# A change to a kernel

A Trainium2 kernel in Tile for eight cores. Each change is traced through the code before it is run; then its result is given, and at the end why.

## The reference

~~~python
import numpy as np
import jax
import jax.numpy as jnp
def _softmax(x, axis=-1):
    return jax.nn.softmax(x, axis=axis)
def _gelu(x):
    return jax.nn.gelu(x, approximate=True)
def _silu(x):
    return jax.nn.silu(x)
def _sigmoid(x):
    return jax.nn.sigmoid(x)
def _layernorm(x, axis=-1, eps=1e-05):
    m = jnp.mean(x, axis=axis, keepdims=True)
    v = jnp.var(x, axis=axis, keepdims=True)
    return (x - m) / jnp.sqrt(v + eps)
def _scatter_add(tgt, idx, src, axis=0):
    return tgt.at[idx].add(src)
def _segment_sum(src, seg, n):
    return jax.ops.segment_sum(src, seg, n)
kernel_name = 'mk_xattn_ffn_d1_seqx_r8_776fa1'
def setup_float32(seed: int=0):
    np.random.seed(seed)
    _w = jnp.asarray
    def _rec_inputs():
        import jax
        import jax.numpy as jnp
        _rk = jax.random.key(0)
        x = 7.22e-05 + 1 * jax.random.normal(jax.random.fold_in(_rk, 1), (16, 128, 256), jnp.float32)
        _lenS = 128 - jax.random.randint(jax.random.fold_in(_rk, 7), (16,), 0, max(1, 128 // 4) + 1, jnp.int32)
        _lenS2 = 128 - jax.random.randint(jax.random.fold_in(_rk, 8), (16,), 0, max(1, 128 // 4) + 1, jnp.int32)
        _ctx_512P = jax.random.normal(jax.random.fold_in(_rk, 11), (16, 16, 64), jnp.float32)
        _ctx_512c = jax.random.dirichlet(jax.random.fold_in(_rk, 511), 0.3 * jnp.ones((16,), jnp.float32), (16, 128))
        _ctx_512t = jnp.einsum('bsk,bkd->bsd', _ctx_512c, _ctx_512P)
        _ctx_512t = _ctx_512t * jax.lax.rsqrt(jnp.mean(jnp.square(_ctx_512t)) + 1e-12) * 0.953939
        ctx_512 = -0.000514642 + 1.00011 * (_ctx_512t + 0.3 * jax.random.normal(jax.random.fold_in(_rk, 611), (16, 128, 64), jnp.float32))
        return (x, ctx_512)
    x, ctx_512 = _rec_inputs()
    def _L0_xattn_setup():
        import jax, jax.numpy as jnp
        import numpy as np
        import math
        NUM_Q_HEADS = 32
        NUM_KV_HEADS = 8
        key = jax.random.key(0)
        k1, k2, k3 = jax.random.split(key, 3)
        B, S, E = (2, 256, 256)
        kv_E = NUM_KV_HEADS * (E // NUM_Q_HEADS)
        q = jax.random.normal(k1, (B, S, E), dtype=jnp.float32)
        k = jax.random.normal(k2, (B, S, kv_E), dtype=jnp.float32)
        v = jax.random.normal(k3, (B, S, kv_E), dtype=jnp.float32)
        return {'q': q, 'k': k, 'v': v}
    _L0_xattn_all = _L0_xattn_setup()
    _L0_xattn_in = {k: v for k, v in _L0_xattn_all.items() if k in ()}
    del _L0_xattn_all
    def _L0_ffn_setup():
        import jax, jax.numpy as jnp
        import numpy as np
        NUM_ACT = 2
        key = jax.random.key(0)
        k1, k2, k3, k4, k5 = jax.random.split(key, 5)
        B, S, D, I, E = (4, 64, 256, 512, 8)
        x = jax.random.normal(k1, (B, S, D), dtype=jnp.float32)
        gate_w = jax.random.normal(k2, (E, D), dtype=jnp.float32) * 0.02
        w1 = jax.random.normal(k3, (E, I, D), dtype=jnp.float32) * 0.02
        w2 = jax.random.normal(k4, (E, D, I), dtype=jnp.float32) * 0.02
        w3 = jax.random.normal(k5, (E, I, D), dtype=jnp.float32) * 0.02
        return {'x': x, 'gate_w': gate_w, 'w1': w1, 'w2': w2, 'w3': w3}
    _L0_ffn_all = _L0_ffn_setup()
    _L0_ffn_in = {k: v for k, v in _L0_ffn_all.items() if k in ('gate_w', 'w1', 'w2', 'w3')}
    del _L0_ffn_all
    return {'x': x, 'ctx_512': ctx_512, 'L0_ffn_gate_w': _L0_ffn_in['gate_w'], 'L0_ffn_w1': _L0_ffn_in['w1'], 'L0_ffn_w2': _L0_ffn_in['w2'], 'L0_ffn_w3': _L0_ffn_in['w3']}
def reference_float32(x, ctx_512, L0_ffn_gate_w, L0_ffn_w1, L0_ffn_w2, L0_ffn_w3):
    import jax
    import jax.numpy as jnp
    def _L0_xattn_ref(q, k, v):
        import jax, jax.numpy as jnp
        import numpy as np
        import math
        NUM_Q_HEADS = 32
        NUM_KV_HEADS = 8
        B, S, E = q.shape
        H, KV = (NUM_Q_HEADS, NUM_KV_HEADS)
        D = E // H
        G = H // KV
        scale = math.sqrt(D)
        qh = q.reshape(B, S, KV, G, D).transpose(0, 2, 3, 1, 4)
        kh = k.reshape(B, S, KV, D).transpose(0, 2, 1, 3)
        vh = v.reshape(B, S, KV, D).transpose(0, 2, 1, 3)
        scores = jnp.einsum('bkgsd,bktd->bkgst', qh, kh) / scale
        weights = jax.nn.softmax(scores, axis=-1)
        out = jnp.einsum('bkgst,bktd->bkgsd', weights, vh)
        return out.transpose(0, 3, 1, 2, 4).reshape(B, S, E)
    def _L0_ffn_ref(x, gate_w, w1, w2, w3):
        import jax, jax.numpy as jnp
        import numpy as np
        NUM_ACT = 2
        B, S, D = x.shape
        xt = x.reshape(-1, D)
        scores = jnp.einsum('ti,ei->te', xt, gate_w)
        probs = jax.nn.softmax(scores, axis=-1)
        expert_weights, expert_indices = jax.lax.top_k(probs, NUM_ACT)
        expert_weights = expert_weights / expert_weights.sum(axis=-1, keepdims=True)
        x1 = jax.nn.silu(jnp.einsum('ti,eoi->teo', xt, w1))
        x3 = jnp.einsum('ti,eoi->teo', xt, w3)
        expert_outs_all = jnp.einsum('teo,eio->tei', x1 * x3, w2)
        sel = jnp.take_along_axis(expert_outs_all, expert_indices[:, :, None], axis=1)
        out = jnp.einsum('tai,ta->ti', sel, expert_weights)
        return out.reshape(B, S, D)
    x = x + _L0_xattn_ref(_layernorm(x, axis=-1), ctx_512, ctx_512)
    x = x + _L0_ffn_ref(_layernorm(x, axis=-1), L0_ffn_gate_w, L0_ffn_w1, L0_ffn_w2, L0_ffn_w3)
    return x
_drawn_inputs = setup_float32
def setup_float32(seed=0):
    import zlib
    import numpy as np
    out = dict(_drawn_inputs(seed))
    spreads = {}
    factors = {'L0_ffn_gate_w': 5.254, 'L0_ffn_w1': 4.615, 'L0_ffn_w2': 4.568, 'L0_ffn_w3': 4.567}
    for name, (base, spread) in spreads.items():
        noise = np.random.default_rng([zlib.crc32(name.encode()), seed]).standard_normal(out[name].shape)
        drawn = base * np.exp(spread * noise) if base else spread * noise
        out[name] = jnp.asarray(drawn.astype(out[name].dtype))
    for name, factor in factors.items():
        out[name] = (out[name] * factor).astype(out[name].dtype)
    return out
def setup_inputs():
    return {k: jnp.asarray(v).astype(jnp.bfloat16) for k, v in setup_float32(0).items()}
def reference(**inputs):
    out = reference_float32(**{k: v.astype(jnp.float32) for k, v in inputs.items()})
    return jax.tree.map(lambda v: v.astype(jnp.bfloat16), out)
~~~

## The kernel

This version passes the check below.

~~~python
from contextlib import ExitStack
import numpy as np
import ml_dtypes
from concourse import bass, mybir
AF = mybir.ActivationFunctionType
OP = mybir.AluOpType
AX = mybir.AxisListType
F32 = mybir.dt.float32
F16 = mybir.dt.float16
I32 = mybir.dt.int32
BF = mybir.dt.bfloat16
PSUM = bass.MemoryType.PSUM
R8 = ("core_a", "core_b", "hbm")
SCALE = float(1.0 / np.sqrt(8.0))
K2MAX = 198.0
def input_shard_spec():
    return {
        "x": (R8, None, None),
        "ctx_512": (R8, None, None),
        "L0_ffn_w1": (R8, None, None),
        "L0_ffn_w2": (R8, None, None),
        "L0_ffn_w3": (R8, None, None),
    }
def slow_path(tc, S):
    nc = tc.nc
    V, A, T, G = nc.vector, nc.scalar, nc.tensor, nc.gpsimd
    xs, cs, idf, gT, wall = S["xs"], S["cs"], S["idf"], S["gT"], S["wall"]
    with tc.tile_pool(name="sl", bufs=1) as sl, tc.tile_pool(name="sps", bufs=1, space=PSUM) as sp:
        q = sl.tile([128, 2, 256], F32, name="sq")
        kf = sl.tile([128, 2, 64], F32, name="skf")
        o = sl.tile([128, 2, 256], F32, name="so")
        mv = sl.tile([128, 2, 2], F32, name="smv")
        st = sl.tile([128, 6], F32, name="sst")
        r = sl.tile([128, 2], F32, name="sr")
        x1 = sl.tile([128, 2, 256], F32, name="sx1")
        xT = sl.tile([128, 2, 2, 128], BF, name="sxT")
        xT32 = sl.tile([128, 2, 2, 128], F32, name="sxT32")
        gt = sl.tile([128, 2, 8], F32, name="sgt")
        def ln(dst, src):
            for b in range(2):
                V.bn_stats(st[:], src[:, b, :])
                V.bn_aggr(mv[:, b, :], st[:])
            V.tensor_scalar(r[:], mv[:, :, 1], 1e-5, None, OP.add)
            for b in range(2):
                G.tensor_tensor(r[:, b:b + 1], r[:, b:b + 1], S["mh"], OP.pow)
            for b in range(2):
                V.tensor_scalar(dst[:, b, :], src[:, b, :], mv[:, b, 0:1], r[:, b:b + 1], OP.subtract, OP.mult)
        ln(q, xs)
        V.tensor_copy(kf[:], cs[:])
        qt = sl.tile([8, 5, 128], F32, name="sqt")
        mx = sl.tile([128, 4], F32, name="smx")
        pe = sl.tile([128, 4, 128], F32, name="spe")
        pt = sl.tile([128, 4, 128], F32, name="spt")
        sm = sl.tile([128, 4], F32, name="ssm")
        xk = sl.tile([128, 40], F32, name="sxk")
        ov = sl.tile([128, 32], F32, name="sov")
        ps5 = sp.tile([8, 4, 128], F32, name="sps5")
        ps6 = sp.tile([8, 128], F32, name="sps6")
        pss = sp.tile([128, 4, 128], F32, name="spss")
        pso = sp.tile([128, 4, 8], F32, name="spso")
        for b in range(2):
            with tc.For_i(0, 8, 1) as kh:
                V.tensor_copy(xk[:, 0:32], q[:, b, bass.ds(kh * 32, 32)])
                V.tensor_copy(xk[:, 32:40], kf[:, b, bass.ds(kh * 8, 8)])
                for g in range(4):
                    T.transpose(ps5[:, g, :], xk[:, g * 8:g * 8 + 8], idf)
                T.transpose(ps6[:], xk[:, 32:40], idf)
                V.tensor_copy(qt[:, 0:4, :], ps5[:])
                V.tensor_copy(qt[:, 4, :], ps6[:])
                for g in range(4):
                    T.matmul(pss[:, g, :], qt[:, g, :], qt[:, 4, :], start=True, stop=True)
                V.reduce_max(mx[:], pss[:], axis=AX.X)
                V.tensor_tensor(pe[:], pss[:], mx[:].unsqueeze(2).to_broadcast([128, 4, 128]), OP.subtract)
                A.activation(pe[:], pe[:], AF.Exp, scale=SCALE)
                V.reduce_sum(sm[:], pe[:], axis=AX.X)
                V.reciprocal(sm[:], sm[:])
                for g in range(4):
                    T.transpose(pss[:, g, :], pe[:, g, :], idf)
                V.tensor_copy(pt[:], pss[:])
                for g in range(4):
                    T.matmul(pso[:, g, :], pt[:, g, :], xk[:, 32:40], start=True, stop=True)
                V.tensor_tensor(ov[:].rearrange("p (g d) -> p g d", d=8), pso[:],
                                sm[:].unsqueeze(2).to_broadcast([128, 4, 8]), OP.mult)
                V.tensor_copy(o[:, b, bass.ds(kh * 32, 32)], ov[:])
        V.tensor_tensor(x1[:], o[:], xs[:], OP.add)
        ln(q, x1)
        tp = sp.tile([128, 2, 128], F32, name="stp")
        lg = sp.tile([128, 8], F32, name="slg")
        m8 = sl.tile([128, 8], F32, name="sm8")
        ex = sl.tile([128, 8], F32, name="sex")
        dn = sl.tile([128, 1], F32, name="sdn")
        for b in range(2):
            for k in range(2):
                T.transpose(tp[:, k, :], q[:, b, k * 128:(k + 1) * 128], idf)
            V.tensor_copy(xT32[:, :, b, :], tp[:])
            V.tensor_copy(xT[:, :, b, :], tp[:])
            for k in range(2):
                T.matmul(lg[:], xT32[:, k, b, :], gT[:, k, :], start=(k == 0), stop=(k == 1))
            V.max(m8[:], lg[:])
            V.tensor_scalar(ex[:], lg[:], m8[:, 0:1], None, OP.subtract)
            A.activation(ex[:], ex[:], AF.Exp)
            V.scalar_tensor_tensor(gt[:, b, :], lg[:], m8[:, 1:2], ex[:], OP.is_ge, OP.mult)
            V.reduce_sum(dn[:], gt[:, b, :], axis=AX.X)
            V.reciprocal(dn[:], dn[:])
            V.tensor_scalar(gt[:, b, :], gt[:, b, :], dn[:], None, OP.mult)
        we = sl.tile([128, 4, 768], BF, name="swe")
        ge = sl.tile([128, 2], F32, name="sge")
        s1 = sl.tile([128, 256], BF, name="ss1")
        hT = sl.tile([128, 4, 256], BF, name="shT")
        h13 = sp.tile([128, 2, 256], F32, name="sh13")
        yp = sp.tile([128, 2, 256], F32, name="syp")
        with tc.For_i(0, 8, 1) as e:
            for c in range(4):
                V.tensor_copy(we[:, c, :], wall[c][:, bass.ds(e, 1), :].rearrange("p o f -> p (o f)"))
            V.tensor_copy(ge[:], gt[:, :, bass.ds(e, 1)].rearrange("p b o -> p (b o)"))
            for c in range(4):
                for j in range(2):
                    for k in range(2):
                        T.matmul(h13[:, j, :], we[:, c, (j * 2 + k) * 128:(j * 2 + k + 1) * 128],
                                 xT[:, k].rearrange("p b t -> p (b t)"), start=(k == 0), stop=(k == 1))
                A.activation(s1[:], h13[:, 0, :], AF.Silu)
                V.tensor_tensor(hT[:, c, :], h13[:, 1, :], s1[:], OP.mult)
            for b in range(2):
                for c in range(4):
                    T.matmul(yp[:, b, :], hT[:, c, b * 128:(b + 1) * 128], we[:, c, 512:768], start=(c == 0), stop=(c == 3))
                V.scalar_tensor_tensor(x1[:, b, :], yp[:, b, :], ge[:, b:b + 1], x1[:, b, :], OP.mult, OP.add)
        for b in range(2):
            V.tensor_copy(S["ob"][b][:], x1[:, b, :])
def kernel(tc, ins, outs):
    nc = tc.nc
    x, ctx, gate = ins["x"], ins["ctx_512"], ins["L0_ffn_gate_w"]
    w1, w2, w3 = ins["L0_ffn_w1"], ins["L0_ffn_w2"], ins["L0_ffn_w3"]
    out = outs[0]
    V, A, T, G = nc.vector, nc.scalar, nc.tensor, nc.gpsimd
    ET = mybir.EngineType
    eye = np.eye(128, dtype=np.float32)
    up = np.triu(np.ones((128, 128), np.float32))
    one = np.ones((128, 128), np.float32)
    iot = np.tile(np.arange(1, 129, dtype=np.float32)[None], (128, 1))
    gm = np.zeros((128, 4), np.float32)
    for p in range(128):
        gm[p, (p // 8) % 4] = 1.0
    ca_d = nc.inline_tensor(eye.astype(np.float16), name="c_a")
    cs_d = nc.inline_tensor(np.concatenate([gm, np.full((128, 1), -0.5, np.float32), np.full((128, 1), np.e, np.float32), eye[:, 0:8]], 1).copy(), name="c_s")
    cb_d = nc.inline_tensor(np.concatenate([eye, up, one, iot], 1).astype(ml_dtypes.bfloat16), name="c_b")
    cf_d = nc.inline_tensor(eye.copy(), name="c_f")
    with tc.tile_pool(name="sb", bufs=1) as sb, tc.tile_pool(name="wk", bufs=2) as wk:
        cs = sb.tile([128, 2, 64], BF, name="cs")
        xs = sb.tile([128, 2, 256], BF, name="xs")
        cm4 = sb.tile([128, 14], F32, name="cm4")
        idh = sb.tile([128, 128], F16, name="idh")
        gw = sb.tile([8, 256], BF, name="gw")
        w1n = sb.tile([128, 4, 256], BF, name="w1n")
        w3n = sb.tile([128, 4, 256], BF, name="w3n")
        w2n = sb.tile([128, 2, 512], BF, name="w2n")
        cb = sb.tile([128, 512], BF, name="cb")
        cf = sb.tile([128, 128], F32, name="cf")
        nc.sync.dma_start(out=xs[:], in_=x.rearrange("b p d -> p b d"))
        nc.scalar.dma_start(out=cs[:], in_=ctx.rearrange("b p d -> p b d"))
        nc.sync.dma_start(out=idh[:], in_=ca_d[:])
        nc.scalar.dma_start(out=cm4[:], in_=cs_d[:])
        nc.sync.dma_start(out=cb[:], in_=cb_d[:])
        nc.sync.dma_start(out=w1n[:], in_=w1.rearrange("e (c p) d -> p (e c) d", p=128))
        nc.sync.dma_start(out=w3n[:], in_=w3.rearrange("e (c p) d -> p (e c) d", p=128))
        nc.sync.dma_start(out=w2n[:], in_=w2.rearrange("e (c p) i -> p (e c) i", p=128))
        nc.sync.dma_start(out=gw[:], in_=gate[:, :])
        nc.sync.dma_start(out=cf[:], in_=cf_d[:])
        idb, upt, ones, iota = cb[:, 0:128], cb[:, 128:256], cb[:, 256:384], cb[:, 384:512]
        mhe = sb.tile([128, 2], F32, name="mhe")
        idf, mh, ebase, id8 = cf[:], mhe[:, 0:1], mhe[:, 1:2], cm4[0:8, 6:14]
        G.memset(mhe[:, 0:1], -0.5)
        G.memset(mhe[:, 1:2], float(np.e))
        wmine = [sb.tile([128, 768], BF, name=f"wmine{c}") for c in range(4)]
        wall = [sb.tile([128, 8, 768], BF, name=f"wall{c}") for c in range(4)]
        qT = [sb.tile([128, 2, 128], F16, name=f"qT{b}") for b in range(2)]
        kpad = [[sb.tile([128, 4, 128], F16, name=f"kpad{b}{h}") for h in range(2)] for b in range(2)]
        va = sb.tile([128, 2, 8, 9], BF, name="va")
        gT = sb.tile([128, 2, 8], F32, name="gT")
        x1 = sb.tile([128, 2, 256], F32, name="x1")
        xn = [sb.tile([128, 256], BF, name=f"xn{b}") for b in range(2)]
        mk = [sb.tile([128, 8], BF, name=f"mk{b}") for b in range(2)]
        gb = [sb.tile([128, 8], BF, name=f"gb{b}") for b in range(2)]
        P = [sb.tile([128, 8, 128], BF, name=f"P{b}") for b in range(2)]
        ST = [sb.tile([128, 8, 128], BF, name=f"ST{b}") for b in range(2)]
        xg = [sb.tile([128, 2, 256], BF, name=f"xg{h}") for h in range(4)]
        gsl = sb.tile([128, 8], F32, name="gsl")
        ob = [sb.tile([128, 256], BF, name=f"ob{b}") for b in range(2)]
        flag = sb.tile([128, 1], F32, name="flag")
        flags = sb.tile([128, 8, 1], F32, name="flags")
        redo = sb.tile([1, 1], I32, name="redo")
        cnti = sb.tile([1, 9], I32, name="cnti")
        warm = sb.tile([128, 512], BF, name="warm")
        lgh = [sb.tile([128, 8], F32, name=f"lgh{b}") for b in range(2)]
        m8 = [sb.tile([128, 8], F32, name=f"m8{b}") for b in range(2)]
        r2 = [sb.tile([128, 1], F32, name=f"r2{b}") for b in range(2)]
        mv2 = [sb.tile([128, 2], F32, name=f"mv2{b}") for b in range(2)]
        st2 = [sb.tile([128, 2, 6], F32, name=f"st2{b}") for b in range(2)]
        kmx = sb.tile([1, 1], F32, name="kmx")
        V.memset(warm[:], 0.0)
        G.memset(va[:], 1.0)
        G.memset(flag[:], 0.0)
        G.memset(cnti[:], 1)
        ged = sb.tile([128, 2], F32, name="ged")
        def gates_a(b):
            d = wk.tile([128, 1], F32, name="gd")
            V.tensor_scalar(d[:], m8[b][:, 1:2], m8[b][:, 0:1], r2[b][:], OP.subtract, OP.mult)
            G.tensor_tensor(ged[:, b:b + 1], ebase, d[:], OP.pow)
        def gates_b():
            g1 = wk.tile([128, 2], F32, name="gg1")
            g2 = wk.tile([128, 2], F32, name="gg2")
            t = [wk.tile([128, 8], F32, name="gt") for b in range(2)]
            return [
                lambda: V.tensor_scalar(g1[:], ged[:], 1.0, None, OP.add),
                lambda: V.reciprocal(g1[:], g1[:]),
                lambda: V.tensor_tensor(g2[:], ged[:], g1[:], OP.mult),
                lambda: V.tensor_tensor(g1[:], g1[:], g2[:], OP.subtract),
                lambda: [V.tensor_scalar(t[b][:], lgh[b][:], m8[b][:, 0:1], g1[:, b:b + 1], OP.is_ge, OP.mult) for b in range(2)],
                lambda: [V.scalar_tensor_tensor(gb[b][:], mk[b][:], g2[:, b:b + 1], t[b][:], OP.mult, OP.add) for b in range(2)],
            ]
        with tc.tile_pool(name="ps_tr", bufs=1, space=PSUM) as ptr, \
             tc.tile_pool(name="ps_av", bufs=2, space=PSUM) as pav, \
             tc.manual_schedule(engines={ET.PE, ET.Activation, ET.DVE, ET.Pool}):
            cst = ExitStack()
            cc = cst.enter_context(tc.collective(replica_groups=[list(range(8))], shared_outs=[w[:] for w in wall], sems=4))
            sct = ExitStack()
            psc = sct.enter_context(tc.tile_pool(name="ps_sc", bufs=2, space=PSUM))
            sm = ptr.tile([128, 512], F32, name="sm")
            nc.scalar.preload_act_table(AF.Exp)
            def dummy(n, dst, w=240, o=144):
                for _ in range(n):
                    T.matmul(dst[:, o:o + w], warm[:, 0:128], warm[:, 0:w], start=True, stop=True)
            dummy(7, sm, 512, 0)
            def w_tr(c):
                tp = w_tr13(c)
                w_tr2(c, tp)
                return tp
            def w_tr13(c):
                tp = ptr.tile([128, 768], BF, name="tr")
                for wi, wn in ((0, w1n), (1, w3n)):
                    for k in range(2):
                        T.transpose(tp[:, (wi * 2 + k) * 128:(wi * 2 + k + 1) * 128], wn[:, c, k * 128:(k + 1) * 128], idb)
                return tp
            def w_tr2(c, tp):
                for k in range(2):
                    T.transpose(tp[:, 512 + k * 128:640 + k * 128], w2n[:, k, c * 128:(c + 1) * 128], idb)
            def w_send(c, tp, eng):
                (A.copy if eng is A else V.tensor_copy)(wmine[c][:], tp[:])
                return cc.remote_dma_broadcast_einops(wall[c][:], wmine[c][:], remote_sem=cc.sems[c], repeat="R p f -> S p R f")
            csr = cs[:].rearrange("p b (k d) -> p b k d", d=8)
            kd = [wk.tile([128, 8, 4, 8], F16, name="kd") for b in range(2)]
            mv = [wk.tile([128, 2], F32, name="mv") for b in range(2)]
            rs1 = [wk.tile([128, 1], F32, name="rs1") for b in range(2)]
            kps, qps = {}, {}
            def kdup(b):
                V.tensor_copy(kd[b][:], csr[:, b].unsqueeze(2).to_broadcast([128, 8, 4, 8]))
            def ktr(b):
                for hf in range(2):
                    if b:
                        kps[b, hf] = sm[:].bitcast(F16)[:, hf * 128:hf * 128 + 128]
                    else:
                        kps[b, hf] = pav.tile([128, 128], F16, name="ops")[:]
                    T.transpose(kps[b, hf], kd[b][:, hf * 4:(hf + 1) * 4, :, :].rearrange("p k s d -> p (k s d)"), idh[:])
            def kmul(b, hf, gs, act=False):
                for g in gs:
                    if act:
                        A.activation(kpad[b][hf][:, g], kps[b, hf], AF.Copy, scale=cm4[:, g:g + 1])
                    else:
                        V.tensor_scalar(kpad[b][hf][:, g], kps[b, hf], cm4[:, g:g + 1], None, OP.mult)
            def qtr(b, pool, nm, copy):
                qps = pool.tile([128, 2, 128], F16, name=nm)
                for hf in range(2):
                    T.transpose(qps[:, hf, :], q[b][:, hf * 128:(hf + 1) * 128], idh[:])
                copy(qT[b][:], qps[:])
            scs, pts, opss = {}, {}, {}
            def qk(i):
                b, hf, rp = i // 4, (i // 2) % 2, i % 2
                sc = scs[i] = psc.tile([128, 2, 512], F32, name="sc")
                for g in range(4):
                    for rr in range(2):
                        r = rp * 2 + rr
                        T.matmul(sc[:, rr, g * 128:(g + 1) * 128],
                                 kpad[b][hf][32 * r:32 * r + 32, g, :],
                                 qT[b][32 * r:32 * r + 32, hf, :],
                                 start=True, stop=True, tile_position=(32 * r, 0))
            def ex(i):
                pts[i] = wk.tile([128, 2, 512], BF, name="pT", bufs=4)
                A.activation(pts[i][:], scs[i][:], AF.Exp, scale=SCALE)
            def new_ops(h):
                if h not in opss:
                    opss[h] = pav.tile([128, 512], F32, name="ops")
                return opss[h]
            def o9(h):
                return opss[h][:, 0:144].rearrange("p (h d) -> p h d", d=9)
            def av(i):
                b, hf, rp = i // 4, (i // 2) % 2, i % 2
                new_ops(i // 2)
                ops = o9(i // 2)
                for rr in range(2):
                    kh = rp * 2 + rr
                    for g in range(4):
                        T.matmul(ops[:, kh * 4 + g, :], pts[i][:, rr, g * 128:(g + 1) * 128], va[:, b, hf * 4 + kh, :], start=True, stop=True)
            xts = {}
            def half_ops(h):
                b, hf = h // 2, h % 2
                ops = o9(h)
                rs = wk.tile([128, 16], F32, name="rs")
                o = wk.tile([128, 16, 8], F32, name="o")
                xh = x1[:, b, hf * 128:(hf + 1) * 128]
                return [
                    lambda: V.reciprocal(rs[:], ops[:, 0:16, 8]),
                    lambda: V.tensor_tensor(o[:], ops[:, 0:16, 0:8], rs[:].unsqueeze(2).to_broadcast([128, 16, 8]), OP.mult),
                    lambda: V.tensor_tensor(xh, o[:].rearrange("p h d -> p (h d)"), xs[:, b, hf * 128:(hf + 1) * 128], OP.add),
                    lambda: V.bn_stats(st2[b][:, hf, :], xh),
                ]
            def half_a(h):
                for f in half_ops(h):
                    f()
            def half_t(h, copy, xps=None):
                b, hf = h // 2, h % 2
                xps = sm[:, 0:128] if xps is None else xps
                T.transpose(xps, x1[:, b, hf * 128:(hf + 1) * 128], idf)
                xts[h] = wk.tile([128, 128], F32, name="xT")
                copy(xts[h][:], xps)
            lg1 = sm[:, 400:408]
            def half_l(h):
                if h == 3:
                    T.matmul(lg1, xts[h][:], gT[:, 1, :], start=False, stop=True)
                else:
                    T.matmul(sm[:, 384 + 8 * h:392 + 8 * h], xts[h][:], gT[:, h % 2, :], start=True, stop=h < 2)
            def half_s(h):
                b, hf = h // 2, h % 2
                lg = sm[:, 384 + 8 * h:392 + 8 * h]
                if hf == 0:
                    V.tensor_copy(lgh[b][:], lg)
                else:
                    V.tensor_tensor(lgh[b][:], lgh[b][:], lg, OP.add)
            ve2s, nmr = {}, {}
            def ln2_a(b):
                V.bn_aggr(mv2[b][:], st2[b][:].rearrange("p h s -> p (h s)"))
            def ln2_b(b):
                ve2s[b] = wk.tile([128, 1], F32, name="ve2")
                V.tensor_scalar(ve2s[b][:], mv2[b][:, 1:2], 1e-5, None, OP.add)
                G.tensor_tensor(r2[b][:], ve2s[b][:], mh, OP.pow)
            def xnorm_a(b):
                nmr[b] = wk.tile([128, 1], F32, name="nmr")
                V.tensor_scalar(nmr[b][:], mv2[b][:, 0:1], -1.0, r2[b][:], OP.mult, OP.mult)
            def xnorm_b(b):
                A.activation(xn[b][:], x1[:, b, :], AF.Identity, scale=r2[b][:], bias=nmr[b][:])
            def top2_a(b):
                V.max(m8[b][:], lg1 if b else lgh[b][:])
            def top2_b(b):
                V.tensor_scalar(mk[b][:], lg1 if b else lgh[b][:], m8[b][:, 1:2], None, OP.is_ge)
            pos = {}
            def cums(b):
                cums_a(b)
                cums_b(b)
            def cums_b(b):
                cps = sm[:, 416 + 8 * b:424 + 8 * b]
                pos[b] = wk.tile([128, 8], F32, name="pos")
                V.tensor_tensor(pos[b][:], cps, mk[b][:], OP.mult)
            def cums_a(b):
                cps = sm[:, 416 + 8 * b:424 + 8 * b]
                if b:
                    T.matmul(cps, ones, mk[0][:], start=True, stop=False)
                T.matmul(cps, upt, mk[b][:], start=(b == 0), stop=True)
            def hot(b, e0, e1, eng=V):
                for e in range(e0, e1):
                    eng.tensor_scalar(P[b][:, e, :], iota, pos[b][:, e:e + 1], None, OP.is_equal)
            st = [wk.tile([128, 6], F32, name="st") for b in range(2)]
            ve = [wk.tile([128, 1], F32, name="ve") for b in range(2)]
            q = [wk.tile([128, 256], F16, name="q") for b in range(2)]
            V.bn_stats(st[0][:], xs[:, 0, :])
            V.bn_aggr(mv[0][:], st[0][:])
            V.tensor_scalar(ve[0][:], mv[0][:, 1:2], 1e-5, None, OP.add)
            G.tensor_tensor(rs1[0][:], ve[0][:], mh, OP.pow)
            kdup(0)
            ktr(0)
            dummy(2, sm)
            V.tensor_scalar(q[0][:], xs[:, 0, :], mv[0][:, 0:1], rs1[0][:], OP.subtract, OP.mult)
            kmul(0, 0, range(4), act=True)
            kmul(0, 1, range(2))
            qtr(0, ptr, "tr", V.tensor_copy)
            dummy(2, sm)
            kmul(0, 1, range(2, 4))
            V.bn_stats(st[1][:], xs[:, 1, :])
            kdup(1)
            V.bn_aggr(mv[1][:], st[1][:])
            V.tensor_scalar(ve[1][:], mv[1][:, 1:2], 1e-5, None, OP.add)
            G.tensor_tensor(rs1[1][:], ve[1][:], mh, OP.pow)
            gmn = wk.tile([8, 1], F32, name="gmn")
            gwc = wk.tile([8, 256], F32, name="gwc")
            qk(0)
            ex(0)
            qk(1)
            ex(1)
            dummy(5, sm)
            ktr(1)
            tp = w_tr13(0)
            kmul(1, 0, range(4))
            V.tensor_scalar(q[1][:], xs[:, 1, :], mv[1][:, 0:1], rs1[1][:], OP.subtract, OP.mult)
            G.tensor_copy(va[:, :, :, 0:8], csr)
            qk(2)
            ex(2)
            w_tr2(0, tp)
            inc = w_send(0, tp, V)
            qk(3)
            ex(3)
            qtr(1, pav, "ops", V.tensor_copy)
            dummy(2, new_ops(0))
            av(0)
            V.reduce_sum(gmn[:], gw[:], axis=AX.X)
            kmul(1, 1, range(4))
            ks = wk.tile([128, 128], F32, name="ks")
            kr = wk.tile([128, 16], F32, name="kr")
            km = wk.tile([128, 1], F32, name="km")
            G.tensor_scalar(gmn[:], gmn[:], 1.0 / 256, None, OP.mult)
            G.tensor_scalar(gwc[:], gw[:], gmn[:], None, OP.subtract)
            G.tensor_tensor(ks[:], cs[:].rearrange("p b f -> p (b f)"), cs[:].rearrange("p b f -> p (b f)"), OP.mult)
            qk(4)
            ex(4)
            av(1)
            tp = w_tr(1)
            half_a(0)
            w_send(1, tp, V)
            qk(5)
            ex(5)
            av(2)
            dummy(4, new_ops(1))
            for k in range(2):
                T.transpose(sm[:, 432 + 8 * k:440 + 8 * k], gwc[:, k * 128:(k + 1) * 128], id8)
            V.tensor_copy(gT[:].rearrange("p k e -> p (k e)"), sm[:, 432:448])
            qk(6)
            ex(6)
            av(3)
            half_t(0, V.tensor_copy)
            dummy(3, opss[1])
            half_a(1)
            qk(7)
            ex(7)
            nc.scalar.preload_act_table(AF.Silu)
            av(4)
            tp = w_tr(2)
            w_send(2, tp, V)
            sct.close()
            psy = sct.enter_context(tc.tile_pool(name="ps_y", bufs=1, space=PSUM))
            yb = [psy.tile([128, 512], F32, name=f"yb{i}") for i in range(4)]
            av(5)
            half_l(0)
            f = half_ops(2)
            f[0]()
            f[1]()
            half_t(1, V.tensor_copy)
            dummy(3, yb[0])
            f[2]()
            half_s(0)
            ln2_a(0)
            f[3]()
            ln2_b(0)
            av(6)
            dummy(2, yb[0])
            av(7)
            half_l(1)
            half_t(2, A.copy, yb[2][:, 0:128])
            tp = w_tr(3)
            dummy(3, yb[0])
            f = half_ops(3)
            f[0]()
            half_s(1)
            f[1]()
            top2_a(0)
            f[2]()
            top2_b(0)
            half_t(3, A.copy, yb[3][:, 0:128])
            cums_a(0)
            f[3]()
            dummy(3, yb[0])
            half_l(2)
            half_l(3)
            dummy(3, yb[0])
            xnorm_a(0)
            ln2_a(1)
            cums_b(0)
            xnorm_b(0)
            ln2_b(1)
            hot(0, 0, 1)
            top2_a(1)
            hot(0, 1, 2)
            top2_b(1)
            hot(0, 2, 4)
            cums_a(1)
            for b in range(2):
                T.matmul(sm[:, 432:440], ones, mk[b][:], start=(b == 0), stop=(b == 1))
            V.tensor_scalar(cnti[0:1, 0:8], sm[0:1, 432:440], 1.0, 128.0, OP.max, OP.min)
            cums_b(1)
            xnorm_a(1)
            xnorm_b(1)
            w_send(3, tp, A)
            hot(1, 0, 2)
            hot(1, 2, 4)
            cm = wk.tile([1, 1], F32, name="cm")
            V.reduce_max(cm[:], sm[0:1, 432:440], axis=AX.X)
            V.tensor_copy(lgh[1][:], lg1)
            dummy(3, yb[0])
            _, vals = nc.values_load_multi_w_load_instructions(
                cnti[:], engines=[ET.PE], min_val=1, max_val=128,
                skip_runtime_bounds_check_because="DVE clamps the counts to 1..128")
            gxt = [(yb[0][:, 0:256], yb[1][:, 0:256]), (yb[2][:, 0:256], yb[2][:, 256:512]),
                   (yb[3][:, 0:256], yb[3][:, 256:512]), (yb[2][:, 0:256], yb[2][:, 256:512])]
            def gather(p, bs=(0, 1)):
                for b in bs:
                    for k in range(2):
                        T.matmul(gxt[p][k], xn[b][:, k * 128:(k + 1) * 128],
                                 P[b][:, p * 2:p * 2 + 2, :].rearrange("p e s -> p (e s)"),
                                 start=(b == 0 and (k == 0 or p == 0)), stop=(b == 1 and (k == 1 or p == 0)))
            gather(0)
            gather(1)
            hot(0, 4, 8, G)
            A.copy(xg[0][:, 0, :], gxt[0][0])
            V.tensor_copy(xg[0][:, 1, :], gxt[0][1])
            A.copy(xg[1][:].rearrange("p k s -> p (k s)"), yb[2][:])
            V.tensor_scalar(cm[:], cm[:], 128.5, None, OP.is_gt)
            hot(1, 4, 8)
            gates_a(0)
            gates_a(1)
            V.reduce_sum(kr[:], ks[:].rearrange("p (k d) -> p k d", d=8), axis=AX.X)
            V.reduce_max(km[:], kr[:], axis=AX.X)
            for c in range(4):
                cc.wait_inc(cc.sems[c], inc, acquire=[wall[c][:]])
            yp = [yb[0], yb[1], yb[3], yb[2]]
            hb = [pav.tile([128, 2, 2, 128], F32, name="ops") for i in range(2)] + [ptr.tile([128, 2, 2, 128], F32, name="tr")]
            nreg = []
            def shapes(es):
                rs = [T.shape_register(e) for e in es]
                nreg.extend(rs)
                one = (vals[8], vals[8])
                T.move_shape(rs, [[(vals[8], vals[e]), one, one, one] for e in es])
            def up_unit(n, c, p):
                h = hb[n % 3]
                for j in range(2):
                    e = p * 2 + j
                    for hh in range(2):
                        for k in range(2):
                            o_ap, x_ap = h[:, hh, j, :], xg[p][:, k, j * 128:(j + 1) * 128]
                            if n > 2:
                                o_ap, x_ap = o_ap.shape_from_register(nreg[e]), x_ap.shape_from_register(nreg[e])
                            T.matmul(o_ap, wall[c][:, e, hh * 256 + k * 128:hh * 256 + (k + 1) * 128], x_ap, start=(k == 0), stop=(k == 1))
                s1 = wk.tile([128, 2, 128], BF, name="s1", bufs=3)
                A.activation(s1[:], h[:, 0], AF.Silu)
                hT = wk.tile([128, 2, 128], BF, name="hT", bufs=4)
                V.tensor_tensor(hT[:], h[:, 1], s1[:], OP.mult)
                return c, p, hT
            def down_unit(c, p, hT):
                for j in range(2):
                    T.matmul(yp[p][:, j * 256:(j + 1) * 256], hT[:, j, :], wall[c][:, p * 2 + j, 512:768],
                             start=(c == 0 and j == 0), stop=(c == 3 and j == 1))
            order = [(c, p) for p0 in (0, 2) for c in range(2) for p in (p0, p0 + 1)] + [(c, p) for c in (2, 3) for p in range(4)]
            queue = []
            ysb = [sb.tile([128, 512], BF, name=f"ysb{p}") for p in range(4)]
            SG = [sb.tile([128, 8, 128], BF, name=f"SG{b}") for b in range(2)]
            stp = sm[:].bitcast(BF).rearrange("p (e t) -> p e t", e=8)
            fin = sm[:].rearrange("p (b d) -> p b d", b=2)
            def st_tr(b):
                for e in range(8):
                    T.transpose(stp[:, e, :], P[b][:, e, :], idb)
            def st_cp(b, h, copy):
                copy(ST[b][:, h * 4:h * 4 + 4, :], stp[:, h * 4:h * 4 + 4, :])
            def st_gate(b, h):
                e0, e1 = h * 4, h * 4 + 4
                G.tensor_tensor(SG[b][:, e0:e1, :], ST[b][:, e0:e1, :], gsl[:, e0:e1].unsqueeze(2).to_broadcast([128, 4, 128]), OP.mult)
            def comb(p, bs=(0, 1)):
                for b in bs:
                    for j in range(2):
                        T.matmul(fin[:, b, :], SG[b][:, 2 * p + j, :], ysb[p][:, j * 256:(j + 1) * 256],
                                 start=(p == 0 and b == 0 and j == 0), stop=(p == 3 and b == 1 and j == 1))
            gops = gates_b()
            for n, (c, p) in enumerate(order):
                queue.append(up_unit(n, c, p))
                if n == 0:
                    shapes(range(4))
                    shapes(range(4, 8))
                    gather(2)
                if n == 1:
                    A.copy(xg[2][:].rearrange("p k s -> p (k s)"), yb[3][:])
                    gather(3)
                if n == 2:
                    A.copy(xg[3][:].rearrange("p k s -> p (k s)"), yb[2][:])
                    T.transpose(sm[0:1, 0:128], km[:], idf)
                    V.reduce_max(kmx[:], sm[0:1, 0:128], axis=AX.X)
                    V.scalar_tensor_tensor(flag[0:1, :], kmx[:], K2MAX, cm[:], OP.is_gt, OP.add)
                if n == 3:
                    st_tr(0)
                    st_cp(0, 0, V.tensor_copy)
                if n == 4:
                    st_cp(0, 1, V.tensor_copy)
                if n == 5:
                    st_tr(1)
                    st_cp(1, 0, A.copy)
                if n == 6:
                    st_cp(1, 1, A.copy)
                if n == 8:
                    for e in range(8):
                        for b in range(2):
                            T.matmul(sm[:, 440 + e:441 + e], P[b][:, e, :], gb[b][:, e:e + 1], start=(b == 0), stop=(b == 1))
                    V.tensor_copy(gsl[:], sm[:, 440:448])
                    for h in range(2):
                        for b in range(2):
                            st_gate(b, h)
                if 2 <= n and gops:
                    gops.pop(0)()
                if n >= 2:
                    c, p, hT = queue.pop(0)
                    down_unit(c, p, hT)
                    if c == 3:
                        (A.copy if p else V.tensor_copy)(ysb[p][:], yp[p][:])
            for i in range(2):
                c, p, hT = queue.pop(0)
                down_unit(c, p, hT)
                if i == 0:
                    comb(0)
                    V.tensor_copy(ysb[2][:], yp[2][:])
                    comb(1)
            for j in range(2):
                A.copy(ysb[3][:, j * 256:(j + 1) * 256], yp[3][:, j * 256:(j + 1) * 256])
            comb(2)
            comb(3)
            every = [sb.tile([128, 8, 256], BF, name=f"every{b}") for b in range(2)]
            cst.close()
            ov = out.rearrange("(r b) p d -> p r b d", b=2)
            def publish(src, fl=False):
                with tc.collective(replica_groups=[list(range(8))], shared_outs=[t[:] for t in every] + [flags[:]] * fl, sems=2 + fl) as cc:
                    if fl:
                        incf = cc.remote_dma_broadcast_einops(flags[:], flag[:], remote_sem=cc.sems[2], repeat="R p f -> S p R f")
                    for b in range(2):
                        src(b)
                        inc = cc.remote_dma_broadcast_einops(every[b][:], ob[b][:], remote_sem=cc.sems[b], repeat="R p f -> S p R f")
                    for b in range(2):
                        cc.wait_inc(cc.sems[b], inc, acquire=[every[b][:]])
                    if fl:
                        cc.wait_inc(cc.sems[2], incf, acquire=[flags[:]])
                nc.sync.dma_start(out=ov[:, :, 0, :], in_=every[0][:])
                nc.scalar.dma_start(out=ov[:, :, 1, :], in_=every[1][:])
            publish(lambda b: V.tensor_tensor(ob[b][:], fin[:, b, :], x1[:, b, :], OP.add), True)
            V.reduce_max(redo[:], flags[0:1, :, 0], axis=AX.X)
            sct.close()
        slow = nc.values_load(redo[:], min_val=0, max_val=2)
        with tc.If(slow != 0):
            slow_path(tc, dict(xs=xs, cs=cs, idf=idf, mh=mh, gT=gT, wall=wall, ob=ob))
            publish(lambda b: None)
~~~

## The check

Each version is built for the chip and then run in the instruction-level simulator with its race detector on. The run must end, and the outputs must be finite and agree with the reference within bounds. A version can fail by a data race, a semaphore race, a deadlock, NaN or inf, wrong values, a read of memory that it has not written, or a refusal by the build. The simulator fills memory that was never written with NaN and refuses most reads of bytes that still belong to an earlier tile. Tile gives a tile its slot at its first write; tiles of one tag take their slots in the order in which the code first writes them, while other ready work may be reordered; a deadlock over slots is found when the kernel is built. The race detector takes semaphore waits and drains, with what follows from them, as order. Queue order serves between TensorE's matmuls and transposes, except in the row-tile case below; on another engine it does not order a compute instruction's write after an earlier compute instruction's read, whatever the distance. It also counts as data races, when nothing orders them, two engines on one PSUM bank and 32-partition quadrant, reads included; two matmuls from different row tiles of one tiling mode into one bank and quadrant; and two Pool instructions in which different Q7 cores both read or both write the same 16 partitions, the cores being counted from each operand's start partition. A wait on an engine's compute instruction covers its earlier compute instructions. Most reads of SBUF or PSUM bytes last written under another tensor's name are refused, padding included.

## Change 1, to the kernel above

~~~diff
--- before.py
+++ after.py
@@ -355,11 +355,11 @@
                 cums_a(b)
                 cums_b(b)
             def cums_b(b):
-                cps = sm[:, 416 + 8 * b:424 + 8 * b]
+                cps = yb[1][:, 8 * b:8 * b + 8]
                 pos[b] = wk.tile([128, 8], F32, name="pos")
                 V.tensor_tensor(pos[b][:], cps, mk[b][:], OP.mult)
             def cums_a(b):
-                cps = sm[:, 416 + 8 * b:424 + 8 * b]
+                cps = yb[1][:, 8 * b:8 * b + 8]
                 if b:
                     T.matmul(cps, ones, mk[0][:], start=True, stop=False)
                 T.matmul(cps, upt, mk[b][:], start=(b == 0), stop=True)
@@ -420,12 +420,13 @@
             ex(4)
             av(1)
             tp = w_tr(1)
+            dummy(3, new_ops(1))
             half_a(0)
             w_send(1, tp, V)
             qk(5)
             ex(5)
             av(2)
-            dummy(4, new_ops(1))
+            dummy(5, new_ops(1))
             for k in range(2):
                 T.transpose(sm[:, 432 + 8 * k:440 + 8 * k], gwc[:, k * 128:(k + 1) * 128], id8)
             V.tensor_copy(gT[:].rearrange("p k e -> p (k e)"), sm[:, 432:448])
@@ -433,14 +434,13 @@
             ex(6)
             av(3)
             half_t(0, V.tensor_copy)
-            dummy(3, opss[1])
+            dummy(4, opss[1])
             half_a(1)
             qk(7)
             ex(7)
             nc.scalar.preload_act_table(AF.Silu)
             av(4)
             tp = w_tr(2)
-            w_send(2, tp, V)
             sct.close()
             psy = sct.enter_context(tc.tile_pool(name="ps_y", bufs=1, space=PSUM))
             yb = [psy.tile([128, 512], F32, name=f"yb{i}") for i in range(4)]
@@ -453,28 +453,28 @@
             dummy(3, yb[0])
             f[2]()
             half_s(0)
-            ln2_a(0)
             f[3]()
-            ln2_b(0)
             av(6)
-            dummy(2, yb[0])
             av(7)
             half_l(1)
             half_t(2, A.copy, yb[2][:, 0:128])
+            w_send(2, tp, A)
             tp = w_tr(3)
-            dummy(3, yb[0])
+            dummy(4, yb[0])
             f = half_ops(3)
             f[0]()
+            ln2_a(0)
+            f[1]()
+            ln2_b(0)
+            f[2]()
             half_s(1)
-            f[1]()
             top2_a(0)
-            f[2]()
+            half_l(2)
+            half_t(3, A.copy, yb[3][:, 0:128])
+            f[3]()
             top2_b(0)
-            half_t(3, A.copy, yb[3][:, 0:128])
             cums_a(0)
-            f[3]()
-            dummy(3, yb[0])
-            half_l(2)
+            dummy(1, yb[0])
             half_l(3)
             dummy(3, yb[0])
             xnorm_a(0)
@@ -489,16 +489,16 @@
             hot(0, 2, 4)
             cums_a(1)
             for b in range(2):
-                T.matmul(sm[:, 432:440], ones, mk[b][:], start=(b == 0), stop=(b == 1))
-            V.tensor_scalar(cnti[0:1, 0:8], sm[0:1, 432:440], 1.0, 128.0, OP.max, OP.min)
+                T.matmul(yb[1][:, 16:24], ones, mk[b][:], start=(b == 0), stop=(b == 1))
+            V.tensor_scalar(cnti[0:1, 0:8], yb[1][0:1, 16:24], 1.0, 128.0, OP.max, OP.min)
             cums_b(1)
+            cm = wk.tile([1, 1], F32, name="cm")
+            V.reduce_max(cm[:], yb[1][0:1, 16:24], axis=AX.X)
             xnorm_a(1)
             xnorm_b(1)
             w_send(3, tp, A)
             hot(1, 0, 2)
             hot(1, 2, 4)
-            cm = wk.tile([1, 1], F32, name="cm")
-            V.reduce_max(cm[:], sm[0:1, 432:440], axis=AX.X)
             V.tensor_copy(lgh[1][:], lg1)
             dummy(3, yb[0])
             _, vals = nc.values_load_multi_w_load_instructions(
~~~

### Trace

1. Hunks in order.
 - `cums_a`/`cums_b`: the prefix-sum target moves from `sm[:, 416+8b:424+8b]` to `yb[1][:, 8b:8b+8]`.
 - After `w_tr(1)`: `dummy(3, new_ops(1))` is added, so `opss[1]` (tag "ops", two slots) gets its first write earlier. Two later dummies grow from 4 to 5 and from 3 to 4.
 - `w_send(2, tp, V)` leaves its place after `w_tr(2)` and returns as `w_send(2, tp, A)` after `half_t(2)`.
 - `ln2_a(0)`/`ln2_b(0)` move later; one `dummy(2, yb[0])` goes and others change length.
 - `half_l(2)` and `half_t(3)` now precede `top2_b(0)` and `cums_a(0)`; `half_l(3)` follows `cums_a(0)` and `dummy(1, yb[0])`.
 - The count matmuls and their readers move from `sm[:, 432:440]` to `yb[1][:, 16:24]`; `cm` is computed earlier.

2. Does `yb[1]` exist when the closures run? `yb` is assigned right after `psc` is closed, and the first call is `cums_a(0)`, later in the same function. The unused `cums` wrapper is not called. The name resolves.

3. Bank budget. `sm` takes 1 bank, "tr" 1, "ops" 2, and `psc` 2 x 2 = 4, making 8. After `sct.close()`, `psy` takes 4 x 2 KiB = 4 banks in their place. `yb[1]` was first written by `gather(0)`; now `cums_a(0)` writes it. Those bytes held an `sc` tile, read last by an `ex(i)`. All `ex` up to 7 are earlier in the code and need nothing from `cums_a(0)`, so the release is reachable.

4. Slot order of tag "ops". First writes run: `kps[0,0]`, `kps[0,1]`, the `qtr(1)` tile, `opss[0]`, `opss[1]`, `opss[2]`, `opss[3]`, `hb[0]`, `hb[1]`. The sequence is unchanged. When the new dummy runs, the live tile is `opss[0]`, whose reader `half_a(0)` comes afterwards. Could `opss[1]` be waiting on `half_a(0)`? No: its slot is that of the `qtr(1)` tile, freed by `copy(qT[1], ...)` long before. `opss[2]` at `av(4)` needs `half_a(0)` done, and `opss[3]` at `av(6)` needs `half_a(1)`; both are V work emitted earlier.

5. Do the dummies damage `opss[1]`? They write columns 144:384 with `start=True`, which clears bits over the bank but leaves data. `av` writes 0:144, each matmul with `start=True, stop=True`, so nothing there accumulates across a dummy. `o9` reads 0:144 only, all written by `av(2)` and `av(3)`.

6. The open accumulation in `lg1`. `half_l(2)` writes `sm[:, 400:408]` with `start=True, stop=False`; `half_l(3)` adds with `start=False`. A start into bank `sm` between them would clear the bits, as the Trainium skill's PSUM page states, and the partial logits would be overwritten.
 - Between them on PE: `half_t(3)` writes `yb[3][:, 0:128]`, `cums_a(0)` writes `yb[1][:, 0:8]`, and `dummy(1, yb[0])` writes `yb[0]`.
 - None touches `sm`. With the old `sm` address `cums_a(0)` would have done so; the move to `yb[1]` closes it. Could the scheduler slip in another `sm` write? PE is named in `manual_schedule`, so its order is the written one.

7. Groups inside `yb[1]`. `cums_a(0)`: one matmul into 0:8, start and stop. `cums_b(0)` reads it on V before `cums_a(1)` in code order, and Tile serialises the same-bank pair. `cums_a(1)`: `ones` x `mk[0]` into 8:16 with start, then `upt` x `mk[1]` without start, adjacent, so the bits are still set. Then the counts into 16:24: start at b=0, add at b=1. That start clears bits of 8:16, but that group is complete and its data stays.

8. Readers of `yb[1]` against `gather(0)`. The `cnti` `tensor_scalar`, `cums_b(1)` and `reduce_max(cm)` all precede `gather(0)`, which writes `yb[1][:, 0:256]` with `start` at b=0. Tracked dependencies make PE wait. Each V instruction has one PSUM tensor input (`mk` is in SBUF). Columns read are columns written.

9. `w_send(2)`. Is `tp` still the tile of `w_tr(2)`? The call precedes `tp = w_tr(3)`: yes. Tag "tr" has one slot, so `w_tr(3)` on PE waits for the ScalarE copy into `wmine[2]`. On ScalarE that copy follows `half_t(2)`'s copy, which needs the PE transpose already ahead of `w_tr(3)`, and that needs V's `f[2]` of half 2. V reaches it without `w_tr(3)`. No cycle. The copy is the same form `w_send(3, tp, A)` uses: bf16 PSUM read, bf16 SBUF write, legal on ScalarE. The issuing engine of the broadcast is not printed; if it is Pool, the later `r2[0]` power merely queues behind it, and the ScalarE copy does not need `r2[0]`. The semaphore is still `cc.sems[2]`, waited once.

10. The V order of the tail. `f[0]` of half 3 needs `av(7)`; `half_s(1)` needs `half_l(1)`; then `top2_a(0)`, `f[3]`, `top2_b(0)`. PE: `half_l(1)`, `half_t(2)`, `w_tr(3)`, four dummies, `half_l(2)` (needs `xts[2]` and, by bank, `half_s(1)`), `half_t(3)` (needs `f[2]`), `cums_a(0)` (needs `mk[0]`), `half_l(3)`. V asks PE for nothing later than `half_l(1)` up to `top2_b(0)`, so the two cannot block each other.

11. Data of the moved lines. `ln2_a(0)` reads `st2[0]`, whose halves `half_a(0)` and `half_a(1)` wrote. `r2[0]` is made before `xnorm_a(0)`. `half_t(3)` follows `f[2]` of half 3, which writes its `x1` half; `f[3]` only reads that half. `f[3]` of half 2 runs before `f` is rebound. Tag "xT": `xts[2]` takes the slot of `xts[0]` after `half_l(0)`, and `xts[3]` that of `xts[1]` after `half_l(1)`; both come earlier on PE. `ln2_a(1)` still follows `f[3]` of half 3.

12. Late users of `sm`. `top2_a(1)`, `top2_b(1)` and the copy into `lgh[1]` read 400:408; no PE write to `sm` follows `half_l(3)` until the `km` transpose at n = 2, which waits for those V reads. The `gsl` columns 440:448 are written anew at n = 8.

13. Weighing. No race, cycle or stale read emerged. The riskiest change is the split of `half_l(2)` from `half_l(3)` around `cums_a(0)`, closed by `cps = yb[1][:, 8 * b:8 * b + 8]`. The unseen part is the queue placement of the broadcast, where either placement stays acyclic. The forecast is a pass.

Verdict before the run: it passes the check (chance of passing: 90 in 100).

### Result

The version passed the check.

## Why change 1 passed

A near version gave wrong values:

~~~text
AssertionError: relative error 2.956015e-01 > 2e-2
assert 0.2956014665532955 < 0.02
~~~

From that version to this one:

~~~diff
--- before.py
+++ after.py
@@ -421,4 +421,5 @@
             av(1)
             tp = w_tr(1)
+            dummy(3, new_ops(1))
             half_a(0)
             w_send(1, tp, V)
@@ -456,7 +457,7 @@
             av(6)
             av(7)
-            w_send(2, tp, V)
             half_l(1)
             half_t(2, A.copy, yb[2][:, 0:128])
+            w_send(2, tp, A)
             tp = w_tr(3)
             dummy(4, yb[0])
@@ -464,5 +465,4 @@
             f[0]()
             ln2_a(0)
-            half_s(1)
             f[1]()
             ln2_b(0)
@@ -470,10 +470,10 @@
             half_s(1)
             top2_a(0)
+            half_l(2)
             half_t(3, A.copy, yb[3][:, 0:128])
             f[3]()
             top2_b(0)
             cums_a(0)
-            dummy(3, yb[0])
-            half_l(2)
+            dummy(1, yb[0])
             half_l(3)
             dummy(3, yb[0])
~~~

The easiest break is the gate logits of block 0. `half_s(0)` copies the first partial product into `lgh[0]`; `half_s(1)` then runs `V.tensor_tensor(lgh[b][:], lgh[b][:], lg, OP.add)`, which adds in place. It therefore has to be issued exactly once, after `half_l(1)` and before `top2_a(0)`. The passing version does that with the single `half_s(1)` between `f[2]()` and `top2_a(0)`.

The near version had two calls: one after `ln2_a(0)` and the one just before `top2_a(0)`. Both read the unchanged `sm[:, 392:400]`, so `lgh[0]` became the first half plus twice the second. `top2_a(0)`, `top2_b(0)` and the gates then used wrong logits, finite and properly ordered, so the only complaint was `relative error 2.956015e-01 > 2e-2`. That rule comes from the code.

The message names no line, but the other differences (`w_send(2, tp, A)`, the dummies, the place of `half_l(2)`) leave every computed value alone. `half_l(2)` may precede `cums_a(0)` because the prefix sums write `yb[1][:, 8 * b:8 * b + 8]`; a `start=True` into `sm` there would clear the open group's bits, by the Trainium skill's PSUM page.

On a chip. No chip run of this version is shown, and a pass in the simulator leaves that open.

The trace in hindsight. The forecast was right. Steps 6 and 10 carried it: step 6 showed that no start into `sm` falls between `half_l(2)` and `half_l(3)`, and step 10 listed the Vector order with `half_s(1)` once, after `half_l(1)`. Step 1 left out the move of `half_s(1)`, and no step said that this call adds in place, so the count of its calls, the fault of the near version, was not tested. The result does not say which engine issues the broadcast, the point step 9 left open because the lines are not printed; it shows only that the placement in use raised no fault in the build or the simulator.

To carry over. When a reordering moves a helper that adds in place into a buffer, count its calls in the new text: one left behind and one inserted give finite, race-free, wrong values.
